# A change to a kernel

A Trainium2 kernel in Tile for eight cores. Each change is traced through the code before it is run; then its result is given, and at the end why.

## The inputs

From the reference program:

~~~python
kernel_name = 'mk_seq_postln_d1_jaxref_r8_cd8388'
~~~

The reference program's inputs, by name, type and shape, before any split over the cores:

~~~text
L0_attn_hidden_states: bfloat16 [2, 1024, 256]
L0_attn_Wq: bfloat16 [2048, 256]
L0_attn_Wk: bfloat16 [512, 256]
L0_attn_Wv: bfloat16 [512, 256]
L0_attn_Wo: bfloat16 [256, 2048]
L0_ffn_gate_w: bfloat16 [64, 256]
L0_ffn_w_gate_up: bfloat16 [64, 352, 256]
L0_ffn_w_down: bfloat16 [64, 256, 176]
L0_ffn_ws_gate_up: bfloat16 [704, 256]
L0_ffn_ws_down: bfloat16 [256, 352]
~~~

## The kernel

This version passes the check below.

~~~python
import contextlib
import math
import ml_dtypes
import numpy as np
import concourse.bass as bass
from concourse import mybir
BF = mybir.dt.bfloat16
F32 = mybir.dt.float32
AF = mybir.ActivationFunctionType
ALU = mybir.AluOpType
AX = mybir.AxisListType
GROUPS = [list(range(8))]
EXPERT = ("core_a", "core_b", "hbm")
KVG = ("core_b", "hbm")
def input_shard_spec():
    return {
        "L0_attn_hidden_states": ("core_a", None, None),
        "L0_attn_Wq": (KVG, None),
        "L0_attn_Wk": (KVG, None),
        "L0_attn_Wv": (KVG, None),
        "L0_attn_Wo": (None, KVG),
        "L0_ffn_w_gate_up": (EXPERT, None, None),
        "L0_ffn_w_down": (EXPERT, None, None),
    }
def _tables():
    bf = ml_dtypes.bfloat16
    inv = 1.0 / 10000.0 ** (np.arange(0, 128, 2, dtype=np.float32) / 128)
    ang = np.arange(1024, dtype=np.float32)[None, :] * np.concatenate([inv, inv])[:, None].astype(np.float32)
    cos = np.cos(ang)
    sin = np.sin(ang)
    sin[:64] *= -1
    cs = np.stack([cos, sin], axis=1).reshape(128, 2048).astype(bf)
    p = np.arange(128)
    ident = np.eye(128)
    upper = (p[:, None] < p[None, :]).astype(np.float32)
    nupper = -upper
    iota2 = np.concatenate([np.repeat(np.arange(32) + 16 * t - 256.0, 2) for t in range(2)])[None].repeat(128, 0)
    gather = np.zeros((128, 4, 128))
    for c in range(4):
        gather[p, c, (p >> 6) * 64 + c * 16 + (p & 15)] = 1
    misc = np.concatenate([ident, upper, nupper, iota2, gather.reshape(128, 512)], axis=1).astype(bf)
    ctab = np.stack([16 * m + (p % 16) - 256.0 for m in range(3)], axis=1).astype(np.float32)
    return cs, misc, ctab
def kernel(tc, ins, outs):
    nc = tc.nc
    x = ins["L0_attn_hidden_states"]
    out = outs[0]
    cs_np, misc_np, ctab_np = _tables()
    cs_d = nc.inline_tensor(cs_np, name="rope_tab")
    misc_d = nc.inline_tensor(misc_np, name="misc_tab")
    ctab_d = nc.inline_tensor(ctab_np, name="slot_tab")
    pc_d = [nc.dram_tensor(f"pc_d{t}", (128, 128), BF) for t in range(2)]
    with tc.sbuf_pool(name="wp", bufs=1) as wp:
        def T(shape, dt, name):
            return wp.tile(shape, dt, name=name)
        wkT = T([128, 2, 128], BF, "wkT")
        xT = T([128, 2, 1024], BF, "xT")
        wqT = T([128, 2, 512], BF, "wqT")
        wvT = T([128, 2, 128], BF, "wvT")
        woT = T([128, 4, 256], BF, "woT")
        gwT = T([128, 2, 64], BF, "gwT")
        wguT = T([128, 2, 8 * 352], BF, "wguT")
        wdA = T([128, 1, 2048], BF, "wdA")
        wdB = T([128, 1, 2048], BF, "wdB")
        wsguT = T([128, 2, 704], BF, "wsguT")
        wsdT = T([128, 3, 256], BF, "wsdT")
        cs_t = T([128, 2, 1024], BF, "cs_t")
        misc = T([128, 1024], BF, "misc")
        ctab = T([128, 3], F32, "ctab")
        xtok = T([128, 8, 256], BF, "xtok")
        tr = nc.sync.dma_start_transpose
        cs_v = cs_d[:, :].rearrange("p (a b) -> p a b", a=2)
        ident = T([128, 128], BF, "ident")
        nc.gpsimd.memset(ident[:], 1.0)
        nc.gpsimd.affine_select(out=ident[:], in_=ident[:], pattern=[[1, 128]], compare_op=ALU.is_equal, fill=0.0, base=0, channel_multiplier=-1)
        xrows = x[0].rearrange("(t p) h -> p t h", p=128)
        nc.scalar.dma_start(out=xtok[:, 0:2], in_=xrows[:, 0:2])
        tr(out=wkT[:], in_=ins["L0_attn_Wk"][:, :])
        nc.scalar.dma_start(out=cs_t[:, :, 0:256], in_=cs_v[:, :, 0:256])
        tr(out=wqT[:], in_=ins["L0_attn_Wq"][:, :])
        tr(out=wvT[:], in_=ins["L0_attn_Wv"][:, :])
        tr(out=xT[:, :, 256:512], in_=x[0, 256:512, :])
        nc.scalar.dma_start(out=cs_t[:, :, 256:1024], in_=cs_v[:, :, 256:1024])
        tr(out=xT[:, :, 512:1024], in_=x[0, 512:1024, :])
        nc.scalar.dma_start(out=misc[:], in_=misc_d[:, :])
        tr(out=woT[:], in_=ins["L0_attn_Wo"][:, :])
        nc.scalar.dma_start(out=xtok[:, 2:8], in_=xrows[:, 2:8])
        tr(out=gwT[:], in_=ins["L0_ffn_gate_w"][:, :])
        wgu2 = ins["L0_ffn_w_gate_up"][:, :, :].rearrange("e f h -> (e f) h")
        wd2 = ins["L0_ffn_w_down"][:, :, :].rearrange("e h f -> (e h) f")
        for i in range(2):
            tr(out=wguT[:, :, 1408 * i : 1408 * i + 1408], in_=wgu2[1408 * i : 1408 * i + 1408, :])
        tr(out=wdA[:], in_=wd2[:, 0:128])
        tr(out=wdB[:], in_=wd2[:, 48:176])
        tr(out=wsguT[:], in_=ins["L0_ffn_ws_gate_up"][:, :])
        tr(out=wsdT[:, 0:2], in_=ins["L0_ffn_ws_down"][:, 0:256])
        tr(out=wsdT[:, 2:3], in_=ins["L0_ffn_ws_down"][:, 224:352])
        nc.sync.dma_start(out=ctab[:], in_=ctab_d[:, :])
        upper = misc[:, 128:256]
        nupper = misc[:, 256:384]
        iota2 = misc[:, 384:512]
        wkR = T([128, 2, 128], BF, "wkR")
        wqR = T([128, 2, 512], BF, "wqR")
        kT = T([128, 1024], BF, "kT")
        qT = T([128, 4, 1024], BF, "qT")
        vA = T([128, 8, 132], BF, "vA")
        zeros = T([128, 512], BF, "zeros")
        nc.vector.memset(zeros[:], 0.0)
        nc.gpsimd.memset(vA[:, :, 128:132], 1.0)
        part = [T([128, 2, 256], BF, f"part{j}") for j in range(4)]
        recv = [T([128, 2, 256], BF, f"recv{j}") for j in range(4)]
        rall = T([128, 4, 4, 2], F32, "rall")
        mhalf = T([128, 1], F32, "mhalf")
        nc.gpsimd.memset(mhalf[:], -0.5)
        hC = [T([128, 384], BF, f"hC{i}") for i in range(2)]
        for i in range(2):
            nc.gpsimd.memset(hC[i][0:64, :], 0.0)
        wguC = T([128, 2, 8, 128], BF, "wguC")
        x1f = [T([128, 256], F32, f"x1f{t}") for t in range(2)]
        x1b = [T([128, 256], BF, f"x1b{t}") for t in range(2)]
        x1lo = [T([128, 256], BF, f"x1lo{t}") for t in range(2)]
        x1T = [T([128, 2, 128], BF, f"x1T{t}") for t in range(2)]
        x1g = [T([128, 8, 256], BF, f"x1g{t}") for t in range(2)]
        posx = [T([128, 8, 8], BF, f"posx{t}") for t in range(2)]
        posr = [T([128, 8, 8], BF, f"posr{t}") for t in range(2)]
        pc = [T([128, 128], BF, f"pc{t}") for t in range(2)]
        pcT = [T([128, 128], BF, f"pcT{t}") for t in range(2)]
        pb = [T([128, 2, 8, 128], BF, f"pb{t}") for t in range(2)]
        swT = [T([128, 2, 8, 128], BF, f"swT{t}") for t in range(2)]
        hsh = T([128, 3, 256], BF, "hsh")
        scale = 1.0 / math.sqrt(128.0)
        jobs = [(p, (0,)) for p in range(2)] + [(p, (0, 1)) for p in (2, 3)] + [(p, (1,)) for p in range(2)]
        nm_ = {k: (2 if len(k[1]) == 1 else 3) for k in jobs}
        yr = {k: T([128, 2 * nm_[k], 256], BF, f"yr{k[0]}_{k[1][0]}") for k in jobs}
        ysb = {k: T([128, 2 * nm_[k], 256], BF, f"ysb{k[0]}_{k[1][0]}") for k in jobs}
        outb = [T([128, 256], BF, f"outb{t}") for t in range(2)]
        og = [T([128, 8, 256], BF, f"og{t}") for t in range(2)]
        S = {(p, t): T([128, 8, 32, 2], BF, f"S{p}_{t}") for p in range(4) for t in range(2)}
        shared = [*recv, *x1g, *posr, *yr.values(), *og]
        ET = mybir.EngineType
        with contextlib.ExitStack() as stack:
            stack.enter_context(tc.manual_schedule(engines={ET.PE, ET.Activation, ET.DVE, ET.Pool}))
            sem = {}
            def open_exchanges():
                sem["cc"] = cc = stack.enter_context(tc.collective(replica_groups=GROUPS, shared_outs=[t[:] for t in shared], sems=len(shared)))
                sem.update({id(t): s for t, s in zip(shared, cc.sems)})
            def send(dst, src, **pat):
                s, cc = sem[id(dst)], sem["cc"]
                inc = cc.remote_dma_broadcast_einops(dst[:], src[:], remote_sem=s, **pat)
                cc.wait_inc(s, inc, acquire=[dst[:]])
            def ln_rs(src, small):
                st = small.tile([128, 6], F32, name="st")
                mv = small.tile([128, 2], F32, name="mv")
                rs = small.tile([128, 1], F32, name="rs")
                nc.vector.bn_stats(out=st[:], in_=src)
                nc.vector.bn_aggr(out=mv[:], in_=st[:])
                nc.vector.tensor_scalar_add(rs[:], mv[:, 1:2], 1e-5)
                nc.gpsimd.tensor_tensor(out=rs[:], in0=rs[:], in1=mhalf[:], op=ALU.pow)
                return mv, rs
            def ln_apply(dst, src, mv, rs, eng=None):
                (eng or nc.vector).tensor_scalar(out=dst, in0=src, scalar1=mv[:, 0:1], scalar2=rs[:, 0:1], op0=ALU.subtract, op1=ALU.mult)
            def chain(t, psum, small, stage):
                v = {}
                def c_sum():
                    xp = psum([128, 512], F32)[:, 0:256]
                    for c in range(4):
                        nc.tensor.matmul(xp, lhsT=misc[:, 512 + 128 * c : 640 + 128 * c], rhs=recv[2 * t + c // 2][:, c % 2, :], start=c == 0, stop=c == 3)
                    if stage:
                        xs = small.tile([128, 256], F32, name="xs")
                        nc.vector.tensor_copy(xs[:], xp)
                        xp = xs[:]
                    mv, rs = ln_rs(xp, small)
                    v["mv"], v["rs"], v["xp"] = mv, rs, xp
                def c_norm():
                    ln_apply(x1b[t][:], v["xp"], v["mv"], v["rs"])
                    send(x1g[t], x1b[t], repeat="R p f -> S p R f")
                def c_low():
                    ln_apply(x1f[t][:], v["xp"], v["mv"], v["rs"])
                    nc.gpsimd.tensor_tensor(out=x1lo[t][:], in0=x1f[t][:], in1=x1b[t][:], op=ALU.subtract)
                def c_tr():
                    tp = psum([128, 1024], BF)[:, 0:256]
                    for k in range(2):
                        nc.tensor.transpose(tp[:, k * 128 : k * 128 + 128], x1b[t][:, k * 128 : k * 128 + 128], ident[:])
                    nc.vector.tensor_copy(x1T[t][:].rearrange("p k q -> p (k q)"), tp)
                def c_logit():
                    lp = psum([128, 512], F32)
                    for k in range(2):
                        nc.tensor.matmul(lp[:, 0:64], lhsT=x1T[t][:, k, :], rhs=gwT[:, k, :], start=k == 0, stop=k == 1)
                    m8 = small.tile([128, 8], F32, name="m8")
                    nm = small.tile([128, 1], F32, name="nm")
                    rep = small.tile([128, 64], F32, name="rep")
                    mk = small.tile([128, 64], BF, name="mk")
                    lg = small.tile([128, 64], F32, name="lg")
                    nc.vector.max(out=m8[:], in_=lp[:, 0:64])
                    nc.vector.tensor_copy(nm[:], m8[:, 0:1])
                    nc.vector.memset(m8[:, 6:8], 3.0e38)
                    nc.vector.match_replace(out=rep[:], in_to_replace=m8[:], in_values=lp[:, 0:64], imm_value=-3.0e38)
                    nc.vector.tensor_single_scalar(mk[:], rep[:], -3.0e38, ALU.is_equal)
                    nc.vector.tensor_scalar(out=lg[:], in0=lp[:, 0:64], scalar1=nm[:, 0:1], scalar2=None, op0=ALU.subtract)
                    v["mk"], v["lg"] = mk, lg
                def c_pos():
                    cnt = psum([128, 512], F32)[:, 0:64]
                    nc.tensor.matmul(cnt, lhsT=nupper if t else upper, rhs=v["mk"][:], start=True, stop=True)
                    nc.vector.scalar_tensor_tensor(
                        out=posx[t][:].rearrange("p s e -> p (s e)"), in0=v["mk"][:],
                        scalar=-209.0 if t else -256.0, in1=cnt, op0=ALU.mult, op1=ALU.add,
                    )
                    send(posr[t], posx[t], rearrange="R p S e -> S p R e")
                def c_exp():
                    if "ex" not in v:
                        v["ex"] = small.tile([128, 64], F32, name="ex")
                    ex = v["ex"]
                    nc.scalar.activation(out=ex[:], in_=v["lg"][:], func=AF.Exp)
                def c_w():
                    ex = v["ex"]
                    ew = small.tile([128, 64], F32, name="ew")
                    zs = small.tile([128, 1], F32, name="zs")
                    sm = small.tile([128, 1], F32, name="sm")
                    dn = small.tile([128, 1], F32, name="dn")
                    nc.gpsimd.tensor_copy(pc[t][:, 0:64], posx[t][:].rearrange("p s e -> p (s e)"))
                    nc.vector.tensor_reduce(out=zs[:], in_=ex[:], op=ALU.add, axis=AX.X)
                    nc.vector.scalar_tensor_tensor(out=ew[:], in0=ex[:], scalar=1.0, in1=v["mk"][:], op0=ALU.mult, op1=ALU.mult, accum_out=sm[:])
                    nc.vector.scalar_tensor_tensor(out=dn[:], in0=zs[:], scalar=1e-20, in1=sm[:], op0=ALU.mult, op1=ALU.add)
                    nc.vector.reciprocal(dn[:], dn[:])
                    nc.vector.tensor_scalar_mul(pc[t][:, 64:128], ew[:], dn[:])
                def c_wt():
                    tp = psum([128, 1024], BF)[:, 0:128]
                    nc.tensor.transpose(tp, pc[t][:], ident[:])
                    nc.vector.tensor_copy(pcT[t][:], tp)
                    nc.sync.dma_start(out=pc_d[t][:, :], in_=pcT[t][:])
                    for q in range(2):
                        nc.sync.dma_start(
                            out=pb[t][:, q].rearrange("p e k -> p (e k)"),
                            in_=pc_d[t][64 * q : 64 * q + 64, :].rearrange("(r e) k -> r (e k)", e=8).unsqueeze(1).to_broadcast([8, 16, 1024]),
                        )
                return [c_sum, c_norm, c_tr, c_logit, c_pos, c_w, c_wt, c_exp, c_low]
            def shared_up(t, i, psum, small):
                f0 = (0, 128, 224)[i]
                gu = psum([128, 512], F32)
                for q in range(2):
                    for k in range(2):
                        nc.tensor.matmul(gu[:, q * 128 : q * 128 + 128], lhsT=wsguT[:, k, q * 352 + f0 : q * 352 + f0 + 128], rhs=x1T[t][:, k, :], start=k == 0, stop=k == 1)
                sg = small.tile([128, 128], BF, name="sgs")
                nc.scalar.activation(out=sg[:], in_=gu[:, 0:128], func=AF.Silu)
                nc.vector.tensor_tensor(out=hsh[:, i, t * 128 : t * 128 + 128], in0=sg[:], in1=gu[:, 128:256], op=ALU.mult)
            def build_s(p, t, dst):
                nc.vector.tensor_tensor(
                    out=dst,
                    in0=posr[t][:, :, 2 * p : 2 * p + 2].unsqueeze(2).to_broadcast([128, 8, 32, 2]),
                    in1=iota2[:, t * 64 : t * 64 + 64].rearrange("p (c e) -> p c e", e=2).unsqueeze(1).to_broadcast([128, 8, 32, 2]),
                    op=ALU.is_equal,
                )
            with (
                tc.psum_pool(name="ps_s", bufs=2) as ps_s,
                tc.psum_pool(name="ps_o", bufs=2) as ps_o,
                tc.psum_pool(name="ps_m", bufs=2) as ps_m,
                tc.sbuf_pool(name="ap", bufs=2) as ap,
            ):
                def cosb(i, j, n):
                    return cs_t[:, i, j * 256 : j * 256 + 256].unsqueeze(1).to_broadcast([128, n, 256])
                def proj_mm(dst, w, c0, j):
                    for k in range(2):
                        nc.tensor.matmul(dst, lhsT=w[:, k, c0 : c0 + 128], rhs=xT[:, k, j * 256 : j * 256 + 256], start=k == 0, stop=k == 1)
                def v_mm(vp, j):
                    for t in range(2):
                        tt = 2 * j + t
                        for k in range(2):
                            nc.tensor.matmul(vp[:, t * 128 : t * 128 + 128], lhsT=xT[:, k, tt * 128 : tt * 128 + 128], rhs=wvT[:, k, :], start=k == 0, stop=k == 1)
                def v_evac(vp, j):
                    nc.scalar.copy(out=vA[:, 2 * j : 2 * j + 2, 0:128], in_=vp.rearrange("p (t d) -> p t d", t=2))
                def rot_weights(dst, src):
                    for half in range(2):
                        a, b = half * 64, 64 - half * 64
                        nc.vector.tensor_copy(
                            dst[:].rearrange("p k (h d) -> p k h d", d=128)[:, :, :, a : a + 64],
                            src[:].rearrange("p k (h d) -> p k h d", d=128)[:, :, :, b : b + 64],
                        )
                def pe_rope(dst, w, wr, c0, j, eng):
                    m = ps_m.tile([128, 2, 256], F32, name="m")
                    proj_mm(m[:, 0, :], w, c0, j)
                    proj_mm(m[:, 1, :], wr, c0, j)
                    t12 = ap.tile([128, 2, 256], BF, name="t12")
                    nc.vector.tensor_tensor(out=t12[:], in0=m[:], in1=cs_t[:, :, j * 256 : j * 256 + 256], op=ALU.mult)
                    eng.tensor_tensor(out=dst, in0=t12[:, 0], in1=t12[:, 1], op=ALU.add)
                def pe_rope_k(j):
                    pe_rope(kT[:, j * 256 : j * 256 + 256], wkT, wkR, 0, j, nc.vector)
                def pe_rope_q(j, h):
                    pe_rope(qT[:, h, j * 256 : j * 256 + 256], wqT, wqR, h * 128, j, nc.vector if h % 2 == 0 else nc.gpsimd)
                def v_block(j):
                    vp = ps_m.tile([128, 512], F32, name="m")
                    v_mm(vp[:, 0:256], j)
                    v_evac(vp[:, 0:256], j)
                def proj_chunks(j):
                    raw = ap.tile([128, 5, 256], BF, name="raw")
                    sw = ap.tile([128, 5, 256], BF, name="sw")
                    def c_kv():
                        m = ps_m.tile([128, 512], F32, name="m")
                        proj_mm(m[:, 0:256], wkT, 0, j)
                        v_mm(m[:, 256:512], j)
                        nc.scalar.copy(out=raw[:, 0, :], in_=m[:, 0:256])
                        v_evac(m[:, 256:512], j)
                    def c_q(hh):
                        m = ps_m.tile([128, 2, 256], F32, name="m")
                        for i in range(2):
                            proj_mm(m[:, i, :], wqT, (2 * hh + i) * 128, j)
                        nc.scalar.copy(out=raw[:, 1 + 2 * hh : 3 + 2 * hh, :], in_=m[:])
                        if hh == 1:
                            nc.gpsimd.dma_start(out=sw[0:64], in_=raw[64:128])
                            nc.gpsimd.dma_start(out=sw[64:128], in_=raw[0:64])
                    def c_rope():
                        tok = slice(j * 256, j * 256 + 256)
                        t1 = ap.tile([128, 5, 256], BF, name="t1")
                        t2 = ap.tile([128, 5, 256], BF, name="t2")
                        nc.vector.tensor_tensor(out=t1[:], in0=raw[:], in1=cosb(0, j, 5), op=ALU.mult)
                        nc.vector.tensor_tensor(out=t2[:], in0=sw[:], in1=cosb(1, j, 5), op=ALU.mult)
                        nc.vector.tensor_tensor(out=kT[:, tok], in0=t1[:, 0], in1=t2[:, 0], op=ALU.add)
                        nc.vector.tensor_tensor(out=qT[:, 0:2, tok], in0=t1[:, 1:3], in1=t2[:, 1:3], op=ALU.add)
                        nc.gpsimd.tensor_tensor(out=qT[:, 2:4, tok], in0=t1[:, 3:5], in1=t2[:, 3:5], op=ALU.add)
                    return [c_kv, lambda: c_q(0), lambda: c_q(1), c_rope]
                def zero_tail():
                    nc.gpsimd.memset(wsdT[0:32, 2, :], 0.0)
                def wgu_copy(k):
                    nc.vector.tensor_copy(
                        wguC[:, k].rearrange("p e (g f) -> p e g f", g=2),
                        wguT[:, k].rearrange("p (e g f) -> p e g f", e=8, g=2)[:, :, :, 112:176],
                    )
                units = [(j, h) for j in range(4) for h in range(4)]
                pTs, ons, oTs = {}, {}, {}
                def stage_s(u):
                    j, h = units[u]
                    ncol = (2 * j + 1) * 256 + 128
                    pT = ap.tile([128, 1920], BF, name="pT", bufs=4)
                    pTs[u] = pT
                    for c0 in range(0, ncol, 1024):
                        cw = min(1024, ncol - c0)
                        sp = ps_s.tile([128, 1024], F32, name="s")
                        for kt in range(c0 // 256, (c0 + cw + 255) // 256):
                            o0 = kt * 256 - c0
                            qs = j * 256 if kt <= 2 * j else j * 256 + 128
                            w = j * 256 + 256 - qs
                            nc.tensor.matmul(sp[:, o0 : o0 + w], lhsT=kT[:, kt * 128 : kt * 128 + 128], rhs=qT[:, h, qs : qs + w], start=True, stop=True)
                        nc.scalar.activation(out=pT[:, c0 : c0 + cw], in_=sp[:, 0:cw], func=AF.Exp, scale=scale)
                    for b0 in (2 * j * 256, (2 * j + 1) * 256):
                        nc.gpsimd.affine_select(
                            out=pT[:, b0 : b0 + 128], in_=pT[:, b0 : b0 + 128], pattern=[[1, 128]],
                            compare_op=ALU.is_ge, fill=0.0, base=0, channel_multiplier=-1,
                        )
                def stage_pv(u):
                    j, h = units[u]
                    pT = pTs.pop(u)
                    op = ps_o.tile([128, 2, 132], F32, name="o")
                    for t in range(2):
                        last = 2 * j + t
                        for kt in range(last + 1):
                            c = kt * 256 + (t * 128 if kt <= 2 * j else 0)
                            nc.tensor.matmul(op[:, t, 0:129], lhsT=pT[:, c : c + 128], rhs=vA[:, kt, 0:129], start=kt == 0, stop=kt == last)
                    rl = rall[:, j, h, :]
                    nc.vector.reciprocal(rl, op[:, :, 128])
                    on = ap.tile([128, 2, 128], BF, name="on", bufs=3)
                    nc.vector.tensor_tensor(out=on[:], in0=op[:, :, 0:128], in1=rl.unsqueeze(2).to_broadcast([128, 2, 128]), op=ALU.mult)
                    ons[u] = on
                def stage_t(u):
                    j, h = units[u]
                    on = ons.pop(u)
                    if h == 0:
                        oTs[j] = ap.tile([128, 4, 256], BF, name="oT")
                    tp = ps_m.tile([128, 2, 128], BF, name="m")
                    for t in range(2):
                        nc.tensor.transpose(tp[:, t, :], on[:, t, :], ident[:])
                    nc.vector.tensor_copy(oTs[j][:, h, :], tp[:].rearrange("p t q -> p (t q)"))
                def stage_wo(j):
                    oT = oTs.pop(j)
                    wop = ps_m.tile([128, 2, 256], F32, name="m")
                    for t in range(2):
                        for h in range(4):
                            nc.tensor.matmul(wop[:, t, :], lhsT=oT[:, h, t * 128 : t * 128 + 128], rhs=woT[:, h, :], start=h == 0, stop=h == 3)
                    nc.vector.scalar_tensor_tensor(out=part[j][:], in0=xtok[:, 2 * j : 2 * j + 2, :], scalar=0.25, in1=wop[:], op0=ALU.mult, op1=ALU.add)
                    send(recv[j], part[j], rearrange="R (a S) b c -> S (R a) b c")
                warm = ps_o.tile([128, 512], F32, name="o")
                for _ in range(7):
                    nc.tensor.matmul(warm[:], lhsT=zeros[:, 0:128], rhs=zeros[:], start=True, stop=True)
                xp0 = ps_m.tile([128, 2, 256], BF, name="m")
                for t in range(2):
                    for k in range(2):
                        nc.tensor.transpose(xp0[:, k, t * 128 : t * 128 + 128], xtok[:, t, k * 128 : k * 128 + 128], ident[:])
                nc.vector.tensor_copy(xT[:, :, 0:256], xp0[:])
                rot_weights(wkR, wkT)
                pe_rope_k(0)
                rot_weights(wqR, wqT)
                pe_rope_q(0, 0)
                v_block(0)
                pe_rope_q(0, 1)
                ch2, ch3 = proj_chunks(2), proj_chunks(3)
                chA = chain(0, lambda sh, dt: ps_m.tile(sh, dt, name="m"), ap, True)
                extra = {
                    0: [lambda: pe_rope_q(0, 2), lambda: pe_rope_k(1)],
                    1: [lambda: pe_rope_q(0, 3), lambda: v_block(1)],
                    2: [lambda: pe_rope_q(1, 0), lambda: pe_rope_q(1, 1)],
                    3: [lambda: pe_rope_q(1, 2), ch2[0]],
                    4: [lambda: pe_rope_q(1, 3), ch2[1]],
                    5: [ch2[2], ch3[0], open_exchanges], 6: [ch3[1]], 7: [ch2[3], ch3[2]], 9: [lambda: wgu_copy(0)], 10: [ch3[3], zero_tail], 11: [lambda: wgu_copy(1)],
                    13: chA[1:2], 14: chA[3:4], 15: chA[5:6],
                }
                s_up = lambda i: (lambda: shared_up(0, i, lambda sh, dt: ps_s.tile(sh, dt, name="s"), ap))
                post = {
                    12: chA[0:1], 13: chA[2:3], 14: [chA[4], chA[7]], 15: chA[6:7], 16: chA[8:9],
                    17: [lambda: build_s(0, 0, S[0, 0][:]), s_up(0), s_up(1), s_up(2), lambda: build_s(1, 0, S[1, 0][:])],
                }
                n = len(units)
                D1, D2 = 2, 3
                for s_ in range(n + D2 + 1):
                    if s_ < n:
                        stage_s(s_)
                    for f in extra.get(s_, []):
                        f()
                    if 0 <= s_ - D1 < n:
                        stage_pv(s_ - D1)
                    if 0 <= s_ - D2 < n:
                        stage_t(s_ - D2)
                    for f in post.get(s_, []):
                        f()
                    w = s_ - D2 - 4
                    if w >= 0 and w % 4 == 0 and w // 4 < 3:
                        stage_wo(w // 4)
                stage_wo(3)
            with (
                tc.psum_pool(name="ps_d", bufs=2) as ps_d,
                tc.psum_pool(name="ps_g", bufs=3) as ps_g,
                tc.psum_pool(name="ps_y", bufs=2) as ps_y,
                tc.psum_pool(name="ps_a", bufs=1) as ps_a,
                tc.sbuf_pool(name="ep", bufs=2) as ep,
            ):
                acc = ps_a.tile([128, 2, 256], F32, name="acc")
                def disp_part(job, xe, r0, nr, k):
                    p, ts = job
                    cs = 16 * nm_[job]
                    dpb = ps_d.tile([128, 512], F32, name="dp")
                    dp = dpb[:, 0 : nr * cs * 2].rearrange("p (r c e) -> p r c e", r=nr, e=2)
                    for r in range(nr):
                        for i, t in enumerate(ts):
                            nc.tensor.matmul(
                                dp[:, r, 16 * i : 16 * i + 32].rearrange("p c e -> p (c e)"),
                                lhsT=x1g[t][:, r0 + r, k * 128 : k * 128 + 128], rhs=S[p, t][:, r0 + r].rearrange("p c e -> p (c e)"),
                                start=i == 0, stop=i == len(ts) - 1, skip_group_check=True,
                            )
                    src = dp.rearrange("p r c e -> p e r c")
                    dst = xe[:, k, :, r0 : r0 + nr, :]
                    if k == 0:
                        nc.scalar.copy(out=dst, in_=src)
                    else:
                        nc.vector.tensor_copy(dst, src)
                def gate_mm(job, e2, xe):
                    p, ts = job
                    mt = nm_[job]
                    n_ = 128 * mt
                    e = 2 * p + e2
                    rhs = [xe[:, k, e2].rearrange("p r c -> p (r c)") for k in range(2)]
                    gA = ps_g.tile([128, 384], F32, name="gu")
                    gC = ps_g.tile([128, 384], F32, name="gu")
                    uA = ps_g.tile([128, 384], F32, name="gu")
                    for k in range(2):
                        nc.tensor.matmul(gA[0:112, 0:n_], lhsT=wguT[:, k, e * 352 : e * 352 + 112], rhs=rhs[k], start=k == 0, stop=k == 1)
                    for k in range(2):
                        nc.tensor.matmul(gC[:, 0:n_], lhsT=wguC[:, k, e, :], rhs=rhs[k], start=k == 0, stop=k == 1)
                    for k in range(2):
                        nc.tensor.matmul(uA[0:112, 0:n_], lhsT=wguT[:, k, e * 352 + 176 : e * 352 + 288], rhs=rhs[k], start=k == 0, stop=k == 1)
                    return gA, gC, uA
                def gate_act(job, e2, g):
                    gA, gC, uA = g
                    mt = nm_[job]
                    n_ = 128 * mt
                    sA = ep.tile([128, 384], BF, name="sA")
                    sC = ep.tile([128, 384], BF, name="sC")
                    nc.scalar.activation(out=sA[0:112, 0:n_], in_=gA[0:112, 0:n_], func=AF.Silu)
                    nc.scalar.activation(out=sC[64:128, 0:n_], in_=gC[0:64, 0:n_], func=AF.Silu)
                    hA = ep.tile([128, 384], BF, name="hA")
                    for h_, s_, u_, p0, p1 in ((hC[e2], sC, gC, 64, 128), (hA, sA, uA, 0, 112)):
                        nc.vector.tensor_tensor(
                            out=h_[p0:p1, 0:n_].rearrange("p (m r a) -> p r m a", m=mt, r=8),
                            in0=s_[p0:p1, 0:n_].rearrange("p (r m a) -> p r m a", m=mt, r=8),
                            in1=u_[p0:p1, 0:n_].rearrange("p (r m a) -> p r m a", m=mt, r=8),
                            op=ALU.mult,
                        )
                    return hA
                def down(job, e2, hA):
                    e = 2 * job[0] + e2
                    for m in range(nm_[job]):
                        yp = ps_y.tile([128, 256], F32, name="yp")
                        nc.tensor.matmul(yp[:], lhsT=hA[0:112, m * 128 : m * 128 + 128], rhs=wdA[0:112, 0, e * 256 : e * 256 + 256], start=True, stop=False)
                        nc.tensor.matmul(yp[:], lhsT=hC[e2][:, m * 128 : m * 128 + 128], rhs=wdB[:, 0, e * 256 : e * 256 + 256], start=False, stop=True)
                        nc.scalar.copy(out=ysb[job][:, e2 * nm_[job] + m, :], in_=yp[:])
                def weights(t, q):
                    es = slice(4 * q, 4 * q + 4)
                    for mm in range(2):
                        eq = ep.tile([128, 4, 128], BF, name="eq", bufs=4)
                        nc.vector.tensor_scalar(out=eq[:], in0=pb[t][:, 0, es, :], scalar1=ctab[:, t + mm : t + mm + 1], scalar2=None, op0=ALU.is_equal)
                        nc.gpsimd.tensor_tensor(out=swT[t][:, mm, es, :], in0=eq[:], in1=pb[t][:, 1, es, :], op=ALU.mult)
                def shared_down(t):
                    for i in range(3):
                        nc.tensor.matmul(acc[:, t, :], lhsT=hsh[:, i, t * 128 : t * 128 + 128], rhs=wsdT[:, i, :], start=i == 0 and t == 0, stop=False, skip_group_check=True)
                def residual(t):
                    for src in (x1b[t], x1lo[t]):
                        nc.tensor.matmul(acc[:, t, :], lhsT=ident[:], rhs=src[:], start=False, stop=False, skip_group_check=True)
                def combine(job, t, fin=False):
                    p, ts = job
                    for e2 in range(2):
                        for mm in range(2):
                            m = mm + (t if len(ts) == 2 else 0)
                            nc.tensor.matmul(acc[:, t, :], lhsT=swT[t][:, mm, 2 * p + e2, :], rhs=yr[job][:, e2 * nm_[job] + m, :], start=False, stop=fin and e2 == 1 and mm == 1, skip_group_check=True)
                def new_dp(sh, dt):
                    return ps_d.tile(sh, dt, name="dp")
                ch = chain(1, new_dp, ep, False)
                xes = {}
                def disp(i, part=None):
                    job = jobs[i]
                    p, ts = job
                    cs = 16 * nm_[job]
                    if i not in xes:
                        xes[i] = ep.tile([128, 2, 2, 8, cs], BF, name=f"xe{cs}")
                    nr = 8 if len(ts) == 1 else 4
                    for r0 in range(0, 8, nr):
                        if part is None or part == r0 // 4:
                            for k in range(2):
                                disp_part(job, xes[i], r0, nr, k)
                def bs(i):
                    p, ts = jobs[i]
                    for t in ts:
                        build_s(p, t, S[p, t][:])
                def finish(t):
                    mv, rs = ln_rs(acc[:, t, :], ep)
                    ln_apply(outb[t][:], acc[:, t, :], mv, rs)
                    send(og[t], outb[t], repeat="R p f -> S p R f")
                steps = [(i, e2) for i in range(len(jobs)) for e2 in range(2)]
                gs, hs = {}, {}
                def mm(k):
                    i, e2 = steps[k]
                    gs[k] = gate_mm(jobs[i], e2, xes[i])
                def act(k):
                    i, e2 = steps[k]
                    hs[k] = gate_act(jobs[i], e2, gs.pop(k))
                def dn(k):
                    i, e2 = steps[k]
                    down(jobs[i], e2, hs.pop(k))
                    if e2:
                        send(yr[jobs[i]], ysb[jobs[i]], rearrange="R (S a) b c -> S (R a) b c")
                def comb(i, t, fin=False):
                    combine(jobs[i], t, fin)
                def new_gu(sh, dt):
                    return ps_g.tile(sh, dt, name="gu")
                weights(0, 0)
                disp(0)
                mm(0), act(0), mm(1)
                ch[0](), act(1), ch[1]()
                dn(0)
                disp(1)
                ch[2](), dn(1), ch[3]()
                mm(2)
                ch[4]()
                act(2), ch[8]()
                mm(3), act(3)
                weights(0, 1)
                shared_down(0), residual(0)
                for i in range(3):
                    shared_up(1, i, new_gu, ep)
                dn(2)
                bs(2)
                dn(3)
                ch[7]()
                shared_down(1)
                disp(2)
                bs(3)
                mm(4), act(4)
                ch[5]()
                comb(0, 0)
                mm(5), act(5)
                ch[6]()
                disp(3, 0), dn(4), disp(3, 1)
                bs(4)
                mm(6), act(6), dn(5)
                comb(1, 0)
                residual(1)
                mm(7), act(7)
                disp(4), dn(6)
                bs(5)
                mm(8), act(8), dn(7)
                weights(1, 0)
                weights(1, 1)
                comb(2, 0)
                mm(9), act(9)
                disp(5), dn(8)
                comb(2, 1)
                mm(10), act(10)
                comb(3, 0, True)
                comb(3, 1)
                dn(9)
                finish(0)
                mm(11), act(11)
                dn(10), dn(11)
                comb(4, 1)
                comb(5, 1, True)
                finish(1)
        for t in range(2):
            for b in range(2):
                (nc.sync if b else nc.scalar).dma_start(
                    out=out[b, t * 512 : t * 512 + 512, :].rearrange("(p r) h -> p r h", r=8),
                    in_=og[t][b * 64 : b * 64 + 64],
                )
~~~

## The check

Each version is built for the chip and then run in the instruction-level simulator with its race detector on. The run must end, and the outputs must be finite and agree with the reference within bounds. A version can fail by a data race, a semaphore race, a deadlock, NaN or inf, wrong values, a read of memory that it has not written, or a refusal by the build. The simulator fills memory that was never written with NaN and refuses most reads of bytes that still belong to an earlier tile. Tile gives a tile its slot at its first write; tiles of one tag take their slots in the order in which the code first writes them, while other ready work may be reordered; a deadlock over slots is found when the kernel is built. The race detector takes semaphore waits and drains, with what follows from them, as order. Queue order serves between TensorE's matmuls and transposes, except in the row-tile case below; on another engine it does not order a compute instruction's write after an earlier compute instruction's read, whatever the distance. It also counts as data races, when nothing orders them, two engines on one PSUM bank and 32-partition quadrant, reads included; two matmuls from different row tiles of one tiling mode into one bank and quadrant; and two Pool instructions in which different Q7 cores both read or both write the same 16 partitions, the cores being counted from each operand's start partition. A wait on an engine's compute instruction covers its earlier compute instructions. Most reads of SBUF or PSUM bytes last written under another tensor's name are refused, padding included.

## Change 1, to the kernel above

~~~diff
--- before.py
+++ after.py
@@ -234,6 +234,8 @@
                             in_=pc_d[t][64 * q : 64 * q + 64, :].rearrange("(r e) k -> r (e k)", e=8).unsqueeze(1).to_broadcast([8, 16, 1024]),
                         )
                 return [c_sum, c_norm, c_tr, c_logit, c_pos, c_w, c_wt, c_exp, c_low]
+            def new_m(sh, dt):
+                return ps_m.tile(sh, dt, name="m")
             def shared_up(t, i, psum, small):
                 f0 = (0, 128, 224)[i]
                 gu = psum([128, 512], F32)
@@ -250,12 +252,11 @@
                     in1=iota2[:, t * 64 : t * 64 + 64].rearrange("p (c e) -> p c e", e=2).unsqueeze(1).to_broadcast([128, 8, 32, 2]),
                     op=ALU.is_equal,
                 )
-            with (
-                tc.psum_pool(name="ps_s", bufs=2) as ps_s,
-                tc.psum_pool(name="ps_o", bufs=2) as ps_o,
-                tc.psum_pool(name="ps_m", bufs=2) as ps_m,
-                tc.sbuf_pool(name="ap", bufs=2) as ap,
-            ):
+            ps_o = stack.enter_context(tc.psum_pool(name="ps_o", bufs=2))
+            ps_m = stack.enter_context(tc.psum_pool(name="ps_m", bufs=2))
+            ap = stack.enter_context(tc.sbuf_pool(name="ap", bufs=2))
+            ep = stack.enter_context(tc.sbuf_pool(name="ep", bufs=2))
+            with tc.psum_pool(name="ps_s", bufs=2) as ps_s:
                 def cosb(i, j, n):
                     return cs_t[:, i, j * 256 : j * 256 + 256].unsqueeze(1).to_broadcast([128, n, 256])
                 def proj_mm(dst, w, c0, j):
@@ -371,9 +372,9 @@
                 def stage_wo(j):
                     oT = oTs.pop(j)
                     wop = ps_m.tile([128, 2, 256], F32, name="m")
-                    for t in range(2):
-                        for h in range(4):
-                            nc.tensor.matmul(wop[:, t, :], lhsT=oT[:, h, t * 128 : t * 128 + 128], rhs=woT[:, h, :], start=h == 0, stop=h == 3)
+                    for h in range(4):
+                        for t in range(2):
+                            nc.tensor.matmul(wop[:, t, :], lhsT=oT[:, h, t * 128 : t * 128 + 128], rhs=woT[:, h, :], start=h == 0 and t == 0, stop=h == 3, skip_group_check=True)
                     nc.vector.scalar_tensor_tensor(out=part[j][:], in0=xtok[:, 2 * j : 2 * j + 2, :], scalar=0.25, in1=wop[:], op0=ALU.mult, op1=ALU.add)
                     send(recv[j], part[j], rearrange="R (a S) b c -> S (R a) b c")
                 warm = ps_o.tile([128, 512], F32, name="o")
@@ -391,7 +392,7 @@
                 v_block(0)
                 pe_rope_q(0, 1)
                 ch2, ch3 = proj_chunks(2), proj_chunks(3)
-                chA = chain(0, lambda sh, dt: ps_m.tile(sh, dt, name="m"), ap, True)
+                chA = chain(0, new_m, ap, True)
                 extra = {
                     0: [lambda: pe_rope_q(0, 2), lambda: pe_rope_k(1)],
                     1: [lambda: pe_rope_q(0, 3), lambda: v_block(1)],
@@ -401,40 +402,31 @@
                     5: [ch2[2], ch3[0], open_exchanges], 6: [ch3[1]], 7: [ch2[3], ch3[2]], 9: [lambda: wgu_copy(0)], 10: [ch3[3], zero_tail], 11: [lambda: wgu_copy(1)],
                     13: chA[1:2], 14: chA[3:4], 15: chA[5:6],
                 }
-                s_up = lambda i: (lambda: shared_up(0, i, lambda sh, dt: ps_s.tile(sh, dt, name="s"), ap))
-                post = {
-                    12: chA[0:1], 13: chA[2:3], 14: [chA[4], chA[7]], 15: chA[6:7], 16: chA[8:9],
-                    17: [lambda: build_s(0, 0, S[0, 0][:]), s_up(0), s_up(1), s_up(2), lambda: build_s(1, 0, S[1, 0][:])],
-                }
+                post = {12: chA[0:1], 13: chA[2:3], 14: [chA[4], chA[7]], 15: chA[6:7]}
                 n = len(units)
                 D1, D2 = 2, 3
-                for s_ in range(n + D2 + 1):
-                    if s_ < n:
-                        stage_s(s_)
+                for s_ in range(n):
+                    stage_s(s_)
                     for f in extra.get(s_, []):
                         f()
-                    if 0 <= s_ - D1 < n:
+                    if s_ >= D1:
                         stage_pv(s_ - D1)
-                    if 0 <= s_ - D2 < n:
+                    if s_ >= D2:
                         stage_t(s_ - D2)
                     for f in post.get(s_, []):
                         f()
                     w = s_ - D2 - 4
                     if w >= 0 and w % 4 == 0 and w // 4 < 3:
                         stage_wo(w // 4)
-                stage_wo(3)
             with (
-                tc.psum_pool(name="ps_d", bufs=2) as ps_d,
                 tc.psum_pool(name="ps_g", bufs=3) as ps_g,
-                tc.psum_pool(name="ps_y", bufs=2) as ps_y,
                 tc.psum_pool(name="ps_a", bufs=1) as ps_a,
-                tc.sbuf_pool(name="ep", bufs=2) as ep,
             ):
                 acc = ps_a.tile([128, 2, 256], F32, name="acc")
-                def disp_part(job, xe, r0, nr, k):
+                def disp_part(job, xe, r0, nr, k, on_act):
                     p, ts = job
                     cs = 16 * nm_[job]
-                    dpb = ps_d.tile([128, 512], F32, name="dp")
+                    dpb = new_m([128, 512], F32)
                     dp = dpb[:, 0 : nr * cs * 2].rearrange("p (r c e) -> p r c e", r=nr, e=2)
                     for r in range(nr):
                         for i, t in enumerate(ts):
@@ -445,7 +437,7 @@
                             )
                     src = dp.rearrange("p r c e -> p e r c")
                     dst = xe[:, k, :, r0 : r0 + nr, :]
-                    if k == 0:
+                    if k == 0 or on_act:
                         nc.scalar.copy(out=dst, in_=src)
                     else:
                         nc.vector.tensor_copy(dst, src)
@@ -455,9 +447,9 @@
                     n_ = 128 * mt
                     e = 2 * p + e2
                     rhs = [xe[:, k, e2].rearrange("p r c -> p (r c)") for k in range(2)]
-                    gA = ps_g.tile([128, 384], F32, name="gu")
-                    gC = ps_g.tile([128, 384], F32, name="gu")
-                    uA = ps_g.tile([128, 384], F32, name="gu")
+                    gA = ps_g.tile([128, 512], F32, name="gu")
+                    gC = ps_g.tile([128, 512], F32, name="gu")
+                    uA = ps_g.tile([128, 512], F32, name="gu")
                     for k in range(2):
                         nc.tensor.matmul(gA[0:112, 0:n_], lhsT=wguT[:, k, e * 352 : e * 352 + 112], rhs=rhs[k], start=k == 0, stop=k == 1)
                     for k in range(2):
@@ -484,11 +476,15 @@
                     return hA
                 def down(job, e2, hA):
                     e = 2 * job[0] + e2
-                    for m in range(nm_[job]):
-                        yp = ps_y.tile([128, 256], F32, name="yp")
-                        nc.tensor.matmul(yp[:], lhsT=hA[0:112, m * 128 : m * 128 + 128], rhs=wdA[0:112, 0, e * 256 : e * 256 + 256], start=True, stop=False)
-                        nc.tensor.matmul(yp[:], lhsT=hC[e2][:, m * 128 : m * 128 + 128], rhs=wdB[:, 0, e * 256 : e * 256 + 256], start=False, stop=True)
-                        nc.scalar.copy(out=ysb[job][:, e2 * nm_[job] + m, :], in_=yp[:])
+                    mt = nm_[job]
+                    for m0 in range(0, mt, 2):
+                        mw = min(2, mt - m0)
+                        yp = ps_o.tile([128, 2, 256], F32, name="o")
+                        for i in range(mw):
+                            ms = slice((m0 + i) * 128, (m0 + i) * 128 + 128)
+                            nc.tensor.matmul(yp[:, i], lhsT=hA[0:112, ms], rhs=wdA[0:112, 0, e * 256 : e * 256 + 256], start=True, stop=False)
+                            nc.tensor.matmul(yp[:, i], lhsT=hC[e2][:, ms], rhs=wdB[:, 0, e * 256 : e * 256 + 256], start=False, stop=True)
+                        nc.scalar.copy(out=ysb[job][:, e2 * mt + m0 : e2 * mt + m0 + mw, :], in_=yp[:, 0:mw])
                 def weights(t, q):
                     es = slice(4 * q, 4 * q + 4)
                     for mm in range(2):
@@ -507,11 +503,9 @@
                         for mm in range(2):
                             m = mm + (t if len(ts) == 2 else 0)
                             nc.tensor.matmul(acc[:, t, :], lhsT=swT[t][:, mm, 2 * p + e2, :], rhs=yr[job][:, e2 * nm_[job] + m, :], start=False, stop=fin and e2 == 1 and mm == 1, skip_group_check=True)
-                def new_dp(sh, dt):
-                    return ps_d.tile(sh, dt, name="dp")
-                ch = chain(1, new_dp, ep, False)
+                ch = chain(1, new_m, ep, False)
                 xes = {}
-                def disp(i, part=None):
+                def disp(i, part=None, on_act=False):
                     job = jobs[i]
                     p, ts = job
                     cs = 16 * nm_[job]
@@ -521,7 +515,7 @@
                     for r0 in range(0, 8, nr):
                         if part is None or part == r0 // 4:
                             for k in range(2):
-                                disp_part(job, xes[i], r0, nr, k)
+                                disp_part(job, xes[i], r0, nr, k, on_act)
                 def bs(i):
                     p, ts = jobs[i]
                     for t in ts:
@@ -547,13 +541,23 @@
                     combine(jobs[i], t, fin)
                 def new_gu(sh, dt):
                     return ps_g.tile(sh, dt, name="gu")
+                bs(0)
+                stage_pv(14), stage_t(13)
+                for i in range(3):
+                    shared_up(0, i, new_gu, ep)
+                stage_pv(15), stage_t(14)
+                disp(0, None, True)
+                stage_t(15)
+                stage_wo(3)
+                chA[8]()
                 weights(0, 0)
-                disp(0)
+                bs(1)
                 mm(0), act(0), mm(1)
                 ch[0](), act(1), ch[1]()
-                dn(0)
+                dn(0), dn(1)
+                ch[2]()
                 disp(1)
-                ch[2](), dn(1), ch[3]()
+                ch[3]()
                 mm(2)
                 ch[4]()
                 act(2), ch[8]()
~~~

### Trace

1. The diff in its order:
 - `new_m` gives a one-bank tile from `ps_m`, tag "m".
 - `ps_o`, `ps_m`, `ap` and a newly early `ep` enter `stack`; only `ps_s` keeps its own `with`.
 - `stage_wo` swaps its loops; `start` holds only at h=0, t=0.
 - `chA` takes `new_m`; posts 16 and 17 go, and the loop runs `range(n)`.
 - `ps_d` and `ps_y` go; `ps_g` and `ps_a` remain in the second `with`.
 - `disp_part` takes its tile from `ps_m` and gains `on_act`.
 - `gA`, `gC`, `uA` become [128,512].
 - `down` writes pairs into one `ps_o` tile [128,2,256] and evacuates each pair with one copy.
 - `ch` uses `new_m`.
 - The attention tail moves into the expert phase, with `bs(0)`, `shared_up(0, ...)` from `new_gu`/`ep`, `disp(0, None, True)`, `stage_wo(3)`, `chA[8]`, `bs(1)`; `dn(1)`, `ch[2]`, `disp(1)` are reordered.

2. Names. `new_m` is defined above `ps_m = stack.enter_context(...)` but is called only later, so the closure finds it. `stage_pv`, `stage_t`, `stage_wo` remain local functions after the `ps_s` block closes, and their pools are still open. This closes.

3. PSUM banks. In attention: `ps_o` 2, `ps_m` 2, and `ps_s` two tiles of 1024 fp32, which is 4 KiB or two banks each. That is 2+2+4 = 8. In the expert phase: 2+2+3+1 = 8. Every "m" and "o" tile is at most 2 KiB. The sum fits exactly.

4. Does the new `stage_wo` lose a half? At h=0, t=0 `start` clears the written bits of the whole bank over four quadrants. At h=0, t=1 columns 256..511 have clear bits, so the matmul overwrites; for h=1..3 both halves add. The Trainium skill's PSUM page states this first idiom for groups at disjoint columns, and TensorE matmuls complete in program order. Correct sums result.

5. `down`. For mt=2: m0=0, mw=2. i=0 runs start then stop; i=1 starts and clears the bank's bits, but i=0 is complete and its data stays. For mt=3: m0=0 with mw=2, then m0=2 with mw=1, and the copy reads `yp[:, 0:1]` only. Destination rows `e2*mt+m0` through +mw reach 6 for e2=1, the extent of `ysb`. No unwritten byte is read.

6. Slots of "m". Can chain 1 wedge two slots? With `stage` False, `c_sum` keeps its `xp` until `ch[8]`. Between them come `ch[2]` (one tile), `disp(1)` (two), `ch[3]`, `ch[4]`. Each of those is read soon after by DVE or ACT and released, so the second slot can serve them in turn. `c_low` needs nothing from a later "m" tile. No cycle appears.

7. The tail. The last loop trip s_=15 does `stage_pv(13)`, `stage_t(12)`, `stage_wo(2)`. Then pv 14, t 13, pv 15, t 14, t 15, `stage_wo(3)`. All sixteen units are consumed once, and `on` never has more than two waiting with three slots. `oT` for j=3 was made at t 12.

8. Moved producers. `bs(0)` writes all of `S[0,0]` before `disp(0)` reads it; `bs(1)` precedes `disp(1)`. `hsh` for t=0 is written by `shared_up(0, ...)` before `shared_down(0)`. `x1lo[0]` comes from `chA[8]` before `residual(0)`. `weights(0, 0)` reads `pb[0]`, filled by `chA[6]` in post 15. `nc.scalar.copy` under `on_act` reads PSUM and writes SBUF, which is legal for ScalarE.

9. SBUF is where the pool move costs space: `ap` and `ep` used to follow one another, and now both live until `stack` closes. Bytes per partition of `wp`, in groups:
 - Weights and tables, `wkT` to `xtok`: 512+4096+2048+512+2048+256+11264+4096+4096+2816+1536+4096+2048+32+4096 = 43552.
 - `ident` to `zeros`: 256+512+2048+2048+8192+2112+1024 = 16192, giving 59744.
 - `part`, `recv`, `rall`, `mhalf`, `hC`, `wguC`: 4096+4096+128+32+1536+4096 = 13984, giving 73728.
 - `x1f` to `x1g`: 2048+1024+1024+1024+8192 = 13312, giving 87040.
 - `posx`, `posr`, `pc`, `pcT`, `pb`, `swT`, `hsh`: 256+256+512+512+8192+8192+1536 = 19456, giving 106496.
 - `yr` and `ysb` at 14336 each, `outb` 1024, `og` 8192, `S` 8192: 46080, giving 152576.

10. `ap`: `t12` 2048; `raw`, `sw`, `t1`, `t2` 5120 each, 20480; `pT` 4×3840 = 15360; `on` 1536; `oT` 4096; `xs` 2048; `rep`, `mk`, `lg`, `ex`, `ew` 2304; eight small columns at two 32-byte slots, 512. The total is 48384, `sgs` having left for `ep`.

11. `ep`: `sA`, `sC`, `hA` 1536 each, 4608; `eq` 4×1024 = 4096; `xe32` 2×2048 = 4096; `xe48` 2×3072 = 6144; `rep`, `mk`, `lg`, `ex`, `ew`, `sgs` 2816; small columns 512. The total is 22272.

12. Is that within the partition? 152576+48384+22272 = 223232 bytes. The Trainium skill's SBUF page gives 224 KiB active and about 208 KiB usable after the 16 KiB DMA-descriptor scratch, or 212992. The sum is 10240 bytes over. Before the change the larger phase was 152576+48896 = 201472, which fits. Could single-use tags occupy one slot instead of two? In `ap` that frees `xs` 1024, about 1152 of the logit group and 256 of columns; in `ep` about 1152 plus 160. The total would still be near 219500, above 212992. Only if the scratch were not reserved, with 229376 available, would it fit; the kernel does issue GpSimd DMAs.

13. Weighing: the arithmetic, matmul groups, slots and moved producers close. The one open fault is the combined residency of `ap` and `ep`, independent of schedule and met at the build. The forecast is a refusal for lack of SBUF space; the doubt left is the exact usable limit.

Verdict before the run: the build refuses it (chance of passing: 27 in 100).

### Result

The version was refused by the build.

~~~text
ValueError: Not enough space for pool "ep" with 21.75 kb per partition, max_allocated=0 in MemoryType.SB. There was 11.59375 kb per partition left
Pool allocated at kernel.py:297
~~~

## Trying a fix

Steps 9 to 12 found this: `ep` needs 21.75 kb, step 11's 22272 bytes, against 11.59375 kb left with `ap` resident. A repair must save 10400 bytes; the 20480 of `raw`, `sw`, `t1`, `t2` are dead before `ep` starts, so the two can share space.

~~~diff
--- before.py
+++ after.py
@@ -256,6 +256,8 @@
             ps_m = stack.enter_context(tc.psum_pool(name="ps_m", bufs=2))
             ap = stack.enter_context(tc.sbuf_pool(name="ap", bufs=2))
-            ep = stack.enter_context(tc.sbuf_pool(name="ep", bufs=2))
-            with tc.psum_pool(name="ps_s", bufs=2) as ps_s:
+            with (
+                tc.psum_pool(name="ps_s", bufs=2) as ps_s,
+                tc.sbuf_pool(name="rp", bufs=2) as rp,
+            ):
                 def cosb(i, j, n):
                     return cs_t[:, i, j * 256 : j * 256 + 256].unsqueeze(1).to_broadcast([128, n, 256])
@@ -293,6 +295,6 @@
                     v_evac(vp[:, 0:256], j)
                 def proj_chunks(j):
-                    raw = ap.tile([128, 5, 256], BF, name="raw")
-                    sw = ap.tile([128, 5, 256], BF, name="sw")
+                    raw = rp.tile([128, 5, 256], BF, name="raw")
+                    sw = rp.tile([128, 5, 256], BF, name="sw")
                     def c_kv():
                         m = ps_m.tile([128, 512], F32, name="m")
@@ -311,6 +313,6 @@
                     def c_rope():
                         tok = slice(j * 256, j * 256 + 256)
-                        t1 = ap.tile([128, 5, 256], BF, name="t1")
-                        t2 = ap.tile([128, 5, 256], BF, name="t2")
+                        t1 = rp.tile([128, 5, 256], BF, name="t1")
+                        t2 = rp.tile([128, 5, 256], BF, name="t2")
                         nc.vector.tensor_tensor(out=t1[:], in0=raw[:], in1=cosb(0, j, 5), op=ALU.mult)
                         nc.vector.tensor_tensor(out=t2[:], in0=sw[:], in1=cosb(1, j, 5), op=ALU.mult)
@@ -422,4 +424,5 @@
                 tc.psum_pool(name="ps_g", bufs=3) as ps_g,
                 tc.psum_pool(name="ps_a", bufs=1) as ps_a,
+                tc.sbuf_pool(name="ep", bufs=2) as ep,
             ):
                 acc = ps_a.tile([128, 2, 256], F32, name="acc")
~~~

`wp` and the smaller `ap` take 180480 bytes; `rp` brings 200960, or `ep` 202752, against 212832 implied by the message, leaving 10080. The last `rp` use is `ch3[3]` in trip 10, so `ep` tiles wait only on work that precedes them in program order. The tail still runs across the boundary with `ap` open. What remains is a fault in the reordered expert phase that the refusal hid; its slots and accumulation groups trace clean. Chance of passing: 85 in 100.

The patched version passed the check.

The run confirms that with `ep` opened after `rp` closes the pools fit, and that the reordered expert phase holds no further fault for the check; the patched version was not run on a chip. The patch cures the fault. It gives up `ep` entering `stack` early; the tail still runs with `ap` open. `t12`, last used by `pe_rope_q(1, 3)` in trip 4, could move to `rp` too, which saves 2048 bytes beside `ep`.

## Why change 1 failed

The rule comes from the message: a pool must fit in what the pools already open leave. The limit of roughly 208 KiB is the Trainium skill's, on its SBUF page. In the passing kernel `ap` and `ep` each stood in their own phase's `with`, `ap` closing before `ep` opened, so only the larger of the two counted beside `wp`.

On a chip. The build refuses this version, so no program exists and nothing reaches a chip.

The trace in hindsight. Steps 9 to 12 decided it, and their sums of 152576, 48384 and 22272 hold on a recount.

Step 12's "The sum is 10240 bytes over" is right against 212992, but the message gives a shortfall of 10400, so 160 fewer bytes were left than the count gives; no printed line shows why.

The result settles step 12's two doubts. The single-use tags of `ep` get no single slot, since its size in the message needs two for each. The scratch is in effect unavailable, since 229376 would have fitted the sum. The trace named no second fault, and the patched version showed none.

To carry over. When a change lets a phase's pool outlive its `with`, add up in bytes every pool open at once, each tag times its `bufs`, and compare with the roughly 208 KiB usable per partition.
